# A change to a kernel

A Trainium2 kernel in raw Bass. Each change is traced through the code before it is run; then its result is given, and at the end why.

## The reference

~~~python
import numpy as np
import jax
import jax.numpy as jnp
def _softmax(x, axis=-1):
    return jax.nn.softmax(x, axis=axis)
def _gelu(x):
    return jax.nn.gelu(x, approximate=True)
def _silu(x):
    return jax.nn.silu(x)
def _sigmoid(x):
    return jax.nn.sigmoid(x)
def _layernorm(x, axis=-1, eps=1e-05):
    m = jnp.mean(x, axis=axis, keepdims=True)
    v = jnp.var(x, axis=axis, keepdims=True)
    return (x - m) / jnp.sqrt(v + eps)
def _scatter_add(tgt, idx, src, axis=0):
    return tgt.at[idx].add(src)
def _segment_sum(src, seg, n):
    return jax.ops.segment_sum(src, seg, n)
kernel_name = 'mk_gnn_preln_d2_gnn_r64_0d249e'
def setup_inputs(seed: int=0):
    np.random.seed(seed)
    _w = jnp.asarray
    def _rec_inputs():
        import jax
        import jax.numpy as jnp
        _gk = jax.random.key(seed)
        x = -0.000202 + 1 * jax.random.normal(jax.random.fold_in(_gk, 1), (50000, 64), jnp.float32)
        src = jax.random.randint(jax.random.fold_in(_gk, 2), (25000,), 0, 50000, jnp.int32)
        dst = jax.random.randint(jax.random.fold_in(_gk, 3), (25000,), 0, 50000, jnp.int32)
        _o = jnp.argsort(dst, stable=True)
        src = src[_o]
        dst = dst[_o]
        edge_attr_64 = 0.000268479 + 0.999861 * jax.random.normal(jax.random.fold_in(_gk, 11), (25000, 64), jnp.float32)
        edge_weight = jax.random.uniform(jax.random.fold_in(_gk, 13), (25000,), jnp.float32, 0.0, 0.999995)
        return (x, src, dst, edge_attr_64, edge_weight)
    x, src, dst, edge_attr_64, edge_weight = _rec_inputs()
    def _L0_gnn_setup():
        import jax, jax.numpy as jnp
        import numpy as np
        N_NODES = 100000
        N_EDGES = 25000
        DIM = 64
        key = jax.random.key(seed)
        ks = jax.random.split(key, 5)
        x = jax.random.normal(ks[0], (N_NODES, DIM), dtype=jnp.float32)
        edge_index = jax.random.randint(ks[1], (2, N_EDGES), 0, N_NODES, dtype=jnp.int64)
        scale = 1.0 / np.sqrt(DIM)
        W1 = jax.random.normal(ks[2], (DIM, DIM), dtype=jnp.float32) * scale
        b1 = jnp.zeros((DIM,), dtype=jnp.float32)
        W2 = jax.random.normal(ks[3], (DIM, DIM), dtype=jnp.float32) * scale
        b2 = jnp.zeros((DIM,), dtype=jnp.float32)
        return {'x': x, 'edge_index': edge_index, 'W1': W1, 'b1': b1, 'W2': W2, 'b2': b2}
    _L0_gnn_all = _L0_gnn_setup()
    _L0_gnn_in = {k: v for k, v in _L0_gnn_all.items() if k in ('W1', 'b1', 'W2', 'b2')}
    del _L0_gnn_all
    def _L1_gnn_setup():
        import jax, jax.numpy as jnp
        import numpy as np
        N, E, HID, HEADS, KHOPS = (10000, 2500, 64, 8, 3)
        D = HID // HEADS
        key = jax.random.key(seed)
        ks = jax.random.split(key, 8)
        s = 1.0 / np.sqrt(HID)
        return {'x': jax.random.normal(ks[0], (N, HID), jnp.float32), 'edge_index': jax.random.randint(ks[1], (2, E), 0, N), 'edge_feature': jax.random.normal(ks[2], (E, HID), jnp.float32), 'edge_weight': jax.random.uniform(ks[3], (E,), jnp.float32), 'Wq': jax.random.normal(ks[4], (HID, HID), jnp.float32) * s, 'bq': jnp.zeros((HID,), jnp.float32), 'Wk': jax.random.normal(ks[5], (HID, HID), jnp.float32) * s, 'bk': jnp.zeros((HID,), jnp.float32), 'Wv': jax.random.normal(ks[6], (HID, HID), jnp.float32) * s, 'bv': jnp.zeros((HID,), jnp.float32), 'hopwise': jnp.ones((KHOPS + 1,), jnp.float32)}
    _L1_gnn_all = _L1_gnn_setup()
    _L1_gnn_in = {k: v for k, v in _L1_gnn_all.items() if k in ('Wq', 'bq', 'Wk', 'bk', 'Wv', 'bv', 'hopwise')}
    del _L1_gnn_all
    return {'x': x, 'src': src, 'dst': dst, 'edge_attr_64': edge_attr_64, 'edge_weight': edge_weight, 'L0_gnn_W1': _L0_gnn_in['W1'], 'L0_gnn_b1': _L0_gnn_in['b1'], 'L0_gnn_W2': _L0_gnn_in['W2'], 'L0_gnn_b2': _L0_gnn_in['b2'], 'L1_gnn_Wq': _L1_gnn_in['Wq'], 'L1_gnn_bq': _L1_gnn_in['bq'], 'L1_gnn_Wk': _L1_gnn_in['Wk'], 'L1_gnn_bk': _L1_gnn_in['bk'], 'L1_gnn_Wv': _L1_gnn_in['Wv'], 'L1_gnn_bv': _L1_gnn_in['bv'], 'L1_gnn_hopwise': _L1_gnn_in['hopwise']}
def reference(x, src, dst, edge_attr_64, edge_weight, L0_gnn_W1, L0_gnn_b1, L0_gnn_W2, L0_gnn_b2, L1_gnn_Wq, L1_gnn_bq, L1_gnn_Wk, L1_gnn_bk, L1_gnn_Wv, L1_gnn_bv, L1_gnn_hopwise):
    import jax
    import jax.numpy as jnp
    def _L0_gnn_ref(x, edge_index, W1, b1, W2, b2):
        import jax, jax.numpy as jnp
        import numpy as np
        N_NODES = 100000
        N_EDGES = 25000
        DIM = 64
        src, dst = (edge_index[0], edge_index[1])
        msg = jax.nn.relu(x[src])
        agg = jax.ops.segment_sum(msg, dst, num_segments=x.shape[0])
        h = (1.0 + 0.0) * x + agg
        h = jax.nn.relu(h @ W1 + b1) @ W2 + b2
        return jax.nn.relu(h)
    def _L1_gnn_ref(x, edge_index, edge_feature, edge_weight, Wq, bq, Wk, bk, Wv, bv, hopwise):
        import jax, jax.numpy as jnp
        import numpy as np
        N, E, HID, HEADS, KHOPS = (10000, 2500, 64, 8, 3)
        D = HID // HEADS
        n = x.shape[0]
        row, col = (edge_index[0], edge_index[1])
        deg = jax.ops.segment_sum(jnp.ones_like(edge_weight), col, num_segments=n)
        deg_inv = jnp.where(deg > 0, deg ** (-0.5), 0.0)
        norm = deg_inv[row] * deg_inv[col] * edge_weight
        Q = jax.nn.relu(x @ Wq + bq).reshape(n, HEADS, D)
        K = (x @ Wk + bk).reshape(n, HEADS, D)
        V = (x @ Wv + bv).reshape(n, HEADS, D)
        ef = edge_feature.reshape(-1, HEADS, D)
        hidden = V * hopwise[0]
        sqrt_d = jnp.sqrt(jnp.asarray(D, x.dtype))
        for hop in range(KHOPS):
            if hop == 0:
                Kj = jax.nn.relu(K[row] + ef)
                msg = norm[:, None, None, None] * jnp.einsum('ehi,ehj->ehij', Kj, V[row])
                M = jax.ops.segment_sum(msg, col, num_segments=n)
                K = jax.ops.segment_sum(norm[:, None, None] * Kj, col, num_segments=n)
            else:
                M = jax.ops.segment_sum(norm[:, None, None, None] * M[row], col, num_segments=n)
                K = jax.ops.segment_sum(norm[:, None, None] * K[row], col, num_segments=n)
            H = jnp.einsum('nhi,nhij->nhj', Q, M)
            nrm = jnp.sqrt(jnp.sum((H / sqrt_d) ** 2, axis=-1))
            H = H / jnp.maximum(jnp.ones_like(nrm), nrm)[..., None]
            hidden = hidden + hopwise[hop + 1] * H
        return hidden.reshape(n, HEADS * D)
    edge_index = jnp.stack([src, dst])
    h = jnp.maximum(_layernorm(x, axis=-1), 0.0)
    x = x + _L0_gnn_ref(h, edge_index, L0_gnn_W1, L0_gnn_b1, L0_gnn_W2, L0_gnn_b2)
    h = jnp.maximum(_layernorm(x, axis=-1), 0.0)
    x = x + _L1_gnn_ref(h, edge_index, edge_attr_64, edge_weight, L1_gnn_Wq, L1_gnn_bq, L1_gnn_Wk, L1_gnn_bk, L1_gnn_Wv, L1_gnn_bv, L1_gnn_hopwise)
    return x
_drawn_inputs = setup_inputs
def setup_inputs(seed=0):
    import zlib
    import numpy as np
    out = dict(_drawn_inputs(seed))
    spreads = {'L0_gnn_b1': (0.0, 0.1),
     'L0_gnn_b2': (0.0, 0.1),
     'L1_gnn_bq': (0.0, 0.549),
     'L1_gnn_bk': (0.0, 0.8),
     'L1_gnn_bv': (0.0, 0.1),
     'L1_gnn_hopwise': (1.0, 0.582)}
    factors = {}
    for name, (base, spread) in spreads.items():
        noise = np.random.default_rng([zlib.crc32(name.encode()), seed]).standard_normal(out[name].shape)
        drawn = base * np.exp(spread * noise) if base else spread * noise
        out[name] = jnp.asarray(drawn.astype(out[name].dtype))
    for name, factor in factors.items():
        out[name] = (out[name] * factor).astype(out[name].dtype)
    return out
~~~

## The kernel

This version passes the check below. Parts that the changes do not touch are left out, as marked.

~~~python
from contextlib import ExitStack
import numpy as np
import concourse.bass as bass
from concourse import mybir
F32 = mybir.dt.float32
BF16 = mybir.dt.bfloat16
I32 = mybir.dt.int32
U32 = mybir.dt.uint32
ALU = mybir.AluOpType
ACT = mybir.ActivationFunctionType
AX = mybir.AxisListType
P = 128
N = 50000
E = 25000
D = 64
HEADS, HD = 8, 8
MW = HEADS * HD * HD
HOPS = 3
# ... lines 19 to 27 left out
NG = 25
GSTEP = (N - NT * P) // (NG - 1)
HT = NT // 2
ET = T // NG
EH = ET // 2
UNITS = 2 * NG
R = 4
W = EH * D
X_STEPS = 9
def here(m):
    return not isinstance(m, int) or 0 <= m < UNITS
def wait(eng, sem, value):
    if not isinstance(value, int) or value > 0:
        eng.wait_ge(sem, value)
def passed(eng, sem, value, note):
    if not isinstance(value, int) or value > 0:
        eng.wait_ge(sem, value)
        eng.sem_inc(note, 1)
def turns(eng, body, behind, ring=2):
    lead = -(-(behind + ring) // ring)
    for m in range(lead * ring):
        body(m, m % ring)
    with eng.Fori(lead, UNITS // ring) as i:
        for b in range(ring):
            body(ring * i + b, b)
    for m in range(UNITS // ring * ring, UNITS + behind):
        body(m, m % ring)
def before_unit(m, b, count):
    return (m - b) * (count // R)
def with_unit(m, b, count):
    return (m - b + R) * (count // R)
def units_in(b):
    return len(range(b, UNITS, R))
class Chain:
    def __init__(self, eng, sem, m, steps):
        self.eng, self.sem, self.base, self.steps, self.n = eng, sem, m * steps, steps, 0
    def step(self, ins):
        ins.then_inc(self.sem, 1)
        self.n += 1
        assert self.n <= self.steps
    def wait(self, ago=0):
        wait(self.eng, self.sem, self.base + self.n - ago)
def edge_cols(m):
    return bass.ds(m * EH, EH)
def norm_stats(ch, varred, q, n, rows, squares, between=None):
    vec = ch.eng
# ... lines 74 to 94 left out
    vec = ch.eng
# ... lines 96 to 99 left out
def gnn(nc, x, src, dst, edge_attr, edge_weight, W1, b1, W2, b2, Wq, bq, Wk, bk, Wv, bv, hopwise,
        mats, slots, out):
    dram = {
# ... lines 103 to 105 left out
        "xd": nc.dram_tensor("x_of_dst", (P, T, D), F32, kind="Internal").ap(),
# ... lines 107 to 109 left out
    with ExitStack() as ctx:
        def sb(name, shape, dt=F32):
            return ctx.enter_context(nc.sbuf_tensor(name, shape, dt))
        s = {"used_semaphores": []}
        s["row_in"] = [ctx.enter_context(nc.semaphore(f"row_in{k}")) for k in range(2 * R)]
        s["ident"] = sb("ident", [P, P])
# ... lines 116 to 119 left out
        s["Wkv"] = sb("Wkv_bias", [D + 1, 2 * D])
# ... lines 121 to 125 left out
        s["hop"] = sb("hop_factors", [P, HOPS + 1])
        s["carry"] = sb("carry", [P, P])
        s["carryT"] = sb("carryT", [P, P])
        s["same"] = sb("same_as_before", [P, T])
# ... lines 130 to 132 left out
        s["acc_end"] = sb("state_of_last_column", [P, MW])
# ... lines 134 to 138 left out
        s["dst_out"] = sb("dst_for_output", [P, T], I32)
# ... lines 140 to 142 left out
        s["wn"] = sb("norm_hop12", [P, T])
# ... lines 144 to 152 left out
        s["Q"] = sb("queries", [P, T, D])
# ... lines 154 to 162 left out
def prepare(nc, s, src, dst, edge_weight, W1, b1, W2, b2, Wq, bq, Wk, bk, Wv, bv, hopwise, mats,
            slots):
    with ExitStack() as ctx:
        def sb(name, shape, dt=F32):
            return ctx.enter_context(nc.sbuf_tensor(name, shape, dt))
        def sem(name):
            return used(s, ctx.enter_context(nc.semaphore(name)))
# ... lines 170 to 240 left out
            def step(ins):
                ins.then_inc(v, 1)
                n[0] += 1
                vec.wait_ge(v, n[0])
            dstt = dstf
            step(vec.tensor_copy(dstt[:, :], s["dst"][:, 0:T]))
            step(vec.tensor_scalar(s["wn"][:, :], s["w"][:, :], 0.0, None, ALU.mult))
# ... lines 248 to 257 left out
            step(vec.tensor_scalar(s["same"][:, 1:T], dif[:, 0:T - 1], -1.0, 1.0, ALU.mult, ALU.add))
# ... lines 259 to 272 left out
            step(vec.tensor_copy(s["dst_out"][:, :], tmp[:, :]))
# ... lines 274 to 280 left out
            step(vec.tensor_scalar(brow[:, 1, :], brow[:, 1, :], s["hop"][0:3, 0:1], None, ALU.mult))
# ... lines 282 to 285 left out
                step(vec.scalar_tensor_tensor(parts[:, :, :], rest[:, :, :], s["ident"][0:3, k:k + 1],
                                              parts[:, :, :], ALU.mult, ALU.add))
# ... lines 288 to 293 left out
def nodes_and_gathers(nc, s, dram, x, out):
    with ExitStack() as ctx:
        def sb(name, shape, dt=F32):
            return ctx.enter_context(nc.sbuf_tensor(name, shape, dt))
        def ps(name):
            return ctx.enter_context(nc.psum_tensor(name, [P, HT * D], F32))
        def sem(name):
            return used(s, ctx.enter_context(nc.semaphore(name)))
# ... lines 302 to 315 left out
        x_in, stored, dst_kept = (sems(n) for n in ("x_in", "stored", "dst_kept"))
# ... lines 317 to 328 left out
        note_p, note_s, zeroed = sem("note_pool"), sem("note_sync"), sem("zeroed")
# ... lines 330 to 382 left out
        def _(act):
            def norm_rows(c, tiles):
                for k in tiles:
                    ins = act.activation(h1[c][:, k, :], x1[c][:, k, :], ACT.Relu,
                                         bias=st2[c][:, 5, k:k + 1], scale=st2[c][:, 4, k:k + 1])
                return ins
            def body(n, b):
# ... lines 390 to 409 left out
                if here(m):
                    act.wait_ge(scaled, m + 1)
                    for k in range(EH):
                        ins = act.activation(s["AG"][:, bass.ds(m * EH + k + 1, 1), 0:D], gs[c][:, k:k + 1, :],
# ... lines 414 to 438 left out
        def _(ten):
            def turn(pt, what, done):
                for k in range(HT // 2):
                    ins = ten.transpose(pt[:, k * P:(k + 1) * P], what[:, 2 * k:2 * k + 2, :], s["ident"][:, :])
                ins.then_inc(done, 1)
            def rows_out(pb, lhs, w, bias, done):
                ten.matmul(pb[:, :], s["ones3"][:, :], repeated(bias, HT // 2), start=True, stop=False,
                           skip_group_check=True)
                for k in range(HT // 2):
                    ins = ten.matmul(pb[:, k * P:(k + 1) * P], lhs[:, k * P:(k + 1) * P], w[:, :],
# ... lines 449 to 474 left out
        def _(vec):
# ... lines 476 to 482 left out
            def body(n, b):
# ... lines 484 to 495 left out
                if here(m):
                    vec.wait_ge(src_normed, m + 1)
                    sums = Chain(vec, v_sums, m, EH)
                    def join(k):
                        t = m * EH + k
                        now = s["AG"][:, bass.ds(t + 1, 1), :]
                        sums.wait()
                        sums.step(vec.scalar_tensor_tensor(now, s["AG"][:, bass.ds(t, 1), :],
                                                           s["same"][:, bass.ds(t, 1)], now, ALU.mult, ALU.add))
# ... lines 505 to 508 left out
                if here(m):
# ... lines 510 to 512 left out
                    ch = Chain(vec, v_z, m, 1)
# ... lines 514 to 540 left out
def complete_sums(nc, s):
    with ExitStack() as ctx:
# ... lines 543 to 552 left out
        def _(vec):
# ... lines 554 to 558 left out
            for f in range(AW):
                col = s["AG"][:, T:0:-1, f]
                vec.tensor_tensor_scan(col, s["notlast"][:, ::-1], col, 0.0, ALU.mult, ALU.add).then_inc(v, 1)
            vec.wait_ge(pe, 2)
            vec.tensor_copy(s["fix"][:, 1, :], pc[:, P:P + AW]).then_inc(v, 1)
def edge_mlp(nc, s, dram):
    with ExitStack() as ctx:
        def sb(name, shape, dt=F32):
            return ctx.enter_context(nc.sbuf_tensor(f"m_{name}", shape, dt))
        def ring(name, shape, dt=F32):
            return [sb(f"{name}{b}", shape, dt) for b in range(R)]
        def sem(name):
            return used(s, ctx.enter_context(nc.semaphore(f"m_{name}")))
        def sems(name):
            return [sem(f"{name}{b}") for b in range(R)]
        def ps(name):
            return ctx.enter_context(nc.psum_tensor(f"mp_{name}", [P, 512], F32))
# ... lines 576 to 581 left out
        ix = ring("dst_now", [P, EH], I32)
# ... lines 583 to 593 left out
        note_p, note_s, note_a, note_t = sem("note_p"), sem("note_s"), sem("note_a"), sem("note_t")
# ... lines 595 to 597 left out
        def _(sync):
            def load(n, b):
                passed(sync, x1_done, n - R + 1, note_s)
                sync.dma_start(xd[b][:, :, :], dram["xd"][:, edge_cols(n), :]).then_inc(x_in[b], 16)
            def body(n, b):
# ... lines 603 to 605 left out
                if here(m):
                    passed(sync, hid_done, m + 1, note_s)
                    sync.dma_start(dram["base"][:, edge_cols(m), :], hid[c][:, :, :]).then_inc(kept[c], 16)
            load(0, 0)
            turns(sync, body, 5, R)
            for b in range(R):
                sync.wait_ge(kept[b], 16 * units_in(b))
        @block.gpsimd
        def _(pool):
# ... lines 615 to 625 left out
            for b in range(R):
                pool.wait_ge(scattered[b], 16 * EH * units_in(b))
        @block.scalar
        def _(act):
            def body(n, b):
# ... lines 631 to 642 left out
                if here(m):
                    act.wait_ge(mm1, m + 1)
                    act.activation(a1[:, :], pa[:, 0:W], ACT.Relu, bias=s["b1"][:, 0:1]).then_inc(relued, 1)
                m, c = n - 4, (b - 4) % R
                if here(m):
                    act.wait_ge(scaled2, m + 1)
                    for k in range(EH):
                        ins = act.activation(h1[c][:, k, :], x1[c][:, k, :], ACT.Relu,
                                             bias=st2[c][:, 5, k:k + 1], scale=st2[c][:, 4, k:k + 1])
                    ins.then_inc(normed2, 1)
# ... lines 653 to 657 left out
                if here(m):
                    act.wait_ge(scaled, m + 1)
                    for k in range(EH):
                        ins = act.activation(h0[c][:, k, :], xd[c][:, k, :], ACT.Relu,
                                             bias=st[c][:, 5, k:k + 1], scale=st[c][:, 4, k:k + 1])
                    ins.then_inc(normed, 1)
# ... lines 664 to 667 left out
                if here(m):
                    passed(act, ends_set, 3 * m + 3, note_a)
                    passed(act, mm3, m + 1, note_a)
                    for k in range(EH):
                        ins = act.activation(s["Q"][:, bass.ds(m * EH + k, 1), :],
                                             pb2[c % 2][:, k * 2 * D + D:(k + 1) * 2 * D].unsqueeze(1), ACT.Relu,
                                             scale=tab[c][:, k, D:D + 1])
                    ins.then_inc(q_done, 1)
# ... lines 676 to 682 left out
        def _(ten):
            def body(n, b):
# ... lines 685 to 690 left out
                if here(m):
                    ten.wait_ge(copied2, m + 1)
                    wait(ten, hid_done, m - 1)
                    for k in range(EH):
                        ins = ten.matmul(pb2[c % 2][:, k * 2 * D:(k + 1) * 2 * D], hT2[:, k * P:(k + 1) * P],
                                         s["Wvq"][:, :], start=True, stop=True)
                    ins.then_inc(mm3, 1)
                m = n - 2
                if here(m):
                    ten.wait_ge(relued, m + 1)
                    wait(ten, x1_done, m)
                    ten.matmul(pb1[:, 0:W], s["ones3"][:, :], repeated(s["b23"], EH // 2), start=True, stop=False,
                               skip_group_check=True)
                    for k in range(EH // 2):
                        ins = ten.matmul(pb1[:, k * P:(k + 1) * P], a1[:, k * P:(k + 1) * P], s["W2"][:, :],
                                         start=False, stop=(k == EH // 2 - 1), skip_group_check=True)
                    ins.then_inc(mm2, 1)
                m, c = n - 4, (b - 4) % R
                if here(m):
                    passed(ten, normed2, m + 1, note_t)
                    passed(ten, copied2, m, note_t)
                    for k in range(EH):
                        ins = ten.transpose(pt2[0:D, k * P:(k + 1) * P], h1[c][:, k, :], s["ident"][:, :])
                    ins.then_inc(turned2, 1)
                m, c = n - 1, (b - 1) % R
                if here(m):
                    ten.wait_ge(summed, m + 1)
                    wait(ten, copied1, m)
                    for k in range(EH // 2):
                        ins = ten.transpose(pt1[:, k * P:(k + 1) * P], h0[c][:, 2 * k:2 * k + 2, :], s["ident"][:, :])
                    ins.then_inc(turned1, 1)
# ... lines 722 to 724 left out
        def _(vec):
            def flat(t):
                return t[:, :, :].rearrange("p j f -> p (j f)")
            def body(n, b):
                m, c = n - 3, (b - 3) % R
                if here(m):
                    def table_part(k):
                        if k == 0:
                            wait(vec, scattered[c], before_unit(m, c, 16 * EH))
                            vec.tensor_copy(tab[c][:, :, D], st[c][:, 4, EH:S2]).then_inc(ends_set, 1)
                        elif k == 1:
                            vec.tensor_copy(tab[c][:, :, D + 1], s["slots"][:, edge_cols(m)]).then_inc(ends_set, 1)
                        elif k == 2:
                            vec.tensor_copy(ix[c][:, :], s["dst_end"][:, edge_cols(m)]).then_inc(ends_set, 1)
# ... lines 739 to 741 left out
                if here(n):
# ... lines 743 to 760 left out
                    ch = Chain(vec, v_norm, n, 6)
# ... lines 762 to 771 left out
                if here(m):
                    vec.wait_ge(mm2, m + 1)
                    vec.scalar_tensor_tensor(flat(x1[c]), pb1[:, 0:W], 0.0, flat(xd[c]),
                                             ALU.max, ALU.add).then_inc(x1_done, 1)
                m, c = n - 1, (b - 1) % R
                if here(m):
                    vec.wait_ge(normed, m + 1)
                    vec.tensor_tensor(h0[c][:, :, :], h0[c][:, :, :], s["AG"][:, bass.ds(m * EH + 1, EH), 0:D],
                                      ALU.add).then_inc(summed, 1)
# ... lines 781 to 784 left out
                if here(m):
                    vec.wait_ge(q_done, m + 1)
                    wait(vec, kept[c], before_unit(m, c, 16))
                    vec.tensor_tensor(hid[c][:, :, :], pb2[c % 2][:, :].rearrange("p (j f) -> p j f", f=2 * D)[:, :, 0:D],
                                      x1[c][:, :, :], ALU.add).then_inc(hid_done, 1)
# ... lines 790 to 792 left out
            vec.memset(hT2[D:D + 1, :], 1.0).then_inc(ones_set, 1)
            turns(vec, body, 5, R)
def ihj(ap):
    return ap.rearrange("p (h i j) -> p h i j", h=HEADS, i=HD)
def over_j(ap):
    return ap.rearrange("p (h i) -> p h i", i=HD).unsqueeze(3).to_broadcast([P, HEADS, HD, HD])
def over_i(ap):
    return ap.rearrange("p (h j) -> p h j", j=HD).unsqueeze(2).to_broadcast([P, HEADS, HD, HD])
def state_rows(dram_t, m):
    return dram_t[bass.ds(m * (EH * P), EH * P), :].rearrange("(j p) f -> p j f", p=P)
def hop_zero(nc, s, dram, edge_attr, retired):
    with ExitStack() as ctx:
        def sb(name, shape, dt=F32):
            return ctx.enter_context(nc.sbuf_tensor(f"z_{name}", shape, dt))
        def two(name, shape, dt=F32):
            return [sb(f"{name}{b}", shape, dt) for b in range(2)]
        def sem(name):
            return ctx.enter_context(nc.semaphore(f"z_{name}"))
# ... lines 811 to 824 stand in the diff
        block = ctx.enter_context(nc.Block())
        ef_rows = edge_attr.rearrange("(p t) f -> p t f", t=T)
        @block.sync
# ... lines 828 to 834 stand in the diff
                if here(m):
                    passed(sync, g_done, m + 1, note_s)
                    sync.dma_start(dram["g"][0][:, edge_cols(m), :], g[o][:, :, :]).then_inc(g_kept[o], 16)
                    passed(sync, acc_done, EH * (m + 1), note_s)
                    sync.dma_start(state_rows(dram["M0"], m), acc[o][:, :, :]).then_inc(stored[o], 16)
            sync.wait_ge(zeroed, 1)
            turns(sync, body, 2)
            for b in range(2):
                sync.wait_ge(stored[b], 16 * NG)
                sync.wait_ge(g_kept[b], 16 * NG)
        @block.gpsimd
        def _(pool):
            for old in retired:
                pool.sem_clear(old)
            top = pool.to_reg(N - 1)
            def body(n, b):
                passed(pool, idx_set, n + 1, note_p)
                for k in range(EH):
                    pool.indirect_dma_start(
                        out=tg[b][0:EP, k, :], out_offset=None, in_=dram["table"],
                        in_offset=bass.IndirectOffsetOnAxis(ap=ix[b][0:EP, k:k + 1], axis=0),
                        bounds_check=top, oob_is_err=False).then_inc(row_in[b], 16)
            turns(pool, body, 0)
# ... lines 858 to 863 stand in the diff
                    ins = ten.transpose(pt[0:D, k * P:(k + 1) * P], tg[b][:, k, 0:D], s["ident"][:, :])
                ins.then_inc(turned, 1)
# ... lines 866 to 884 stand in the diff
                ins.then_inc(v_done, 1)
            turns(act, body, 0)
        @block.vector
        def _(vec):
            def set_index(m, b):
                vec.tensor_copy(ix[b][:, :], s["src"][:, edge_cols(m)]).then_inc(idx_set, 1)
            def outer(m, o, ch, k):
                ch.step(vec.tensor_tensor(ihj(pr[k][:, :]), over_j(kj[o][:, k, :]), over_i(vs[o][:, k, :]), ALU.mult))
            def join(m, o, ch, k, steps_ago):
                before = acc[o][:, k - 1, :] if k else acc[1 - o][:, EH - 1, :]
                wait(vec, acc_done, EH * m + k)
                ch.wait(steps_ago)
                vec.scalar_tensor_tensor(acc[o][:, k, :], before, s["same"][:, bass.ds(m * EH + k, 1)], pr[k][:, :],
                                         ALU.mult, ALU.add).then_inc(acc_done, 1)
            def body(n, b):
# ... lines 900 to 923 stand in the diff
                    vec.tensor_tensor(wn[b][:, :], s["w"][:, edge_cols(n)], tg[b][:, :, D], ALU.mult).then_inc(wn_set, 1)
                    ch2.step(vec.tensor_copy(s["sidx"][:, edge_cols(n)], tg[b][:, :, D + 1]))
                if here(m):
                    join(m, o, ch, 1, 0)
                if here(n):
                    vec.wait_ge(wn_set, n + 1)
# ... lines 930 to 947 stand in the diff
                vec.memset(tg[b][:, :, :], 0.0)
                vec.memset(ef[b][:, :, :], 0.0)
                set_index(b, b)
            vec.drain().then_inc(zeroed, 1)
            vec.wait_ge(zeroed, 1)
            turns(vec, body, 1)
            vec.wait_ge(acc_done, T)
            vec.tensor_copy(s["acc_end"][:, :], acc[1][:, EH - 1, :]).then_inc(ended, 1)
def hop_next(nc, s, dram, hop):
    keep = hop < HOPS - 1
    with ExitStack() as ctx:
        def sb(name, shape, dt=F32):
            return ctx.enter_context(nc.sbuf_tensor(f"n{hop}_{name}", shape, dt))
        def two(name, shape, dt=F32):
            return [sb(f"{name}{b}", shape, dt) for b in range(2)]
        def sem(name):
# ... lines 964 to 976 stand in the diff
        block = ctx.enter_context(nc.Block())
        @block.sync
        def _(sync):
# ... lines 980 to 994 stand in the diff
            top = pool.to_reg(SLOTS - 1)
            def body(n, b):
                passed(pool, idx_set, n + 1, note_p)
                passed(pool, multiplied, EH * (n - R + 1), note_p)
                if keep:
                    passed(pool, acc_done, EH * (n - R + 1), note_p)
                for k in range(EH):
                    pool.indirect_dma_start(
                        out=mg[b][0:EP, k, :], out_offset=None, in_=dram[f"M{hop - 1}"],
                        in_offset=bass.IndirectOffsetOnAxis(ap=ix[b][0:EP, k:k + 1], axis=0),
                        bounds_check=top, oob_is_err=False).then_inc(row_in[b], 16)
            turns(pool, body, 0, R)
        @block.scalar
        def _(act):
            def body(n, b):
                if here(n):
                    act.wait_ge(row_in[b], rows_in(n, b))
                    for k in range(EH):
                        act.activation(mg[b][:, k:k + 1, :], mg[b][:, k:k + 1, :], ACT.Copy,
                                       scale=s["wn"][:, bass.ds(n * EH + k, 1)]).then_inc(weighted, 1)
                m, o, c = n - 2, b % 2, (b - 2) % R
                if here(m):
                    act.wait_ge(headed, m + 1)
                    wait(act, g_kept[o], 8 * (m - o))
                    if not keep:
                        act.wait_ge(extra, EH * (m + 1))
                    act.activation(g[o][:, :, :].rearrange("p t f -> p (t f)"), pg[c][:, 0:W], ACT.Copy).then_inc(g_done, 1)
            turns(act, body, 2, R)
        @block.tensor
        def _(ten):
            def body(n, b):
                ten.wait_ge(multiplied, EH * (n + 1))
                wait(ten, g_done, n - R + 1)
                for r in range(HD):
                    part = pr[b % 2][:, :, :].rearrange("p t (h i j) -> p (t h) i j", h=HEADS, i=HD)[:, :, r, :]
                    ins = ten.matmul(pg[b][:, 0:W].rearrange("p (c j) -> p c j", j=HD), s["ident"][:, :], part,
                                     start=(r == 0), stop=(r == HD - 1))
                ins.then_inc(headed, 1)
            turns(ten, body, 0, R)
        @block.vector
        def _(vec):
            def set_index(m, b):
                vec.tensor_copy(ix[b][:, :], s["sidx"][:, edge_cols(m)]).then_inc(idx_set, 1)
            def body(n, b):
                if here(n):
# ... lines 1040 to 1053 stand in the diff
                            over_j(s["Q"][:, bass.ds(t, 1), :].rearrange("p t f -> p (t f)")),
                            ALU.mult).then_inc(multiplied, 1)
                        if k == 0 and here(n + 3):
                            set_index(n + 3, (b + 3) % R)
                m, o = n - 1, (b - 1) % R
                if not keep and here(m):
                    vec.wait_ge(headed, m + 1)
                    for k in range(EH):
                        wait(vec, extra, EH * m + k)
                        gx = s["gx"][:, hop, :]
# ... lines 1064 to 1070 stand in the diff
                    vec.wait_ge(zeroed, R + keep)
                if b < R - 1:
                    set_index(b, b)
# ... lines 1074 to 1080 stand in the diff
            return ctx.enter_context(nc.sbuf_tensor(f"e{hop}_{name}", shape, dt))
        def sem(name):
            return ctx.enter_context(nc.semaphore(f"e{hop}_{name}"))
        row, prod = sb("first_state", [P, MW]), sb("first_product", [P, MW])
        pc = ctx.enter_context(nc.psum_tensor(f"e{hop}_carry", [P, 512], F32))
        carried, got, fixed, put, v, zeroed = (sem("carried"), sem("got"), sem("fixed"), sem("put"), sem("steps"),
                                               sem("zeroed"))
        block = ctx.enter_context(nc.Block())
        @block.tensor
        def _(ten):
            ten.matmul(pc[:, :], s["carry"][:, :], s["acc_end"][:, :], start=True, stop=True).then_inc(carried, 1)
        @block.gpsimd
        def _(pool):
            top = pool.to_reg(SLOTS - 1)
            slot = bass.IndirectOffsetOnAxis(ap=s["slot_x"][0:EP, 0:1], axis=0)
            pool.wait_ge(zeroed, 1)
            pool.indirect_dma_start(out=row[0:EP, :], out_offset=None, in_=dram[f"M{hop}"], in_offset=slot,
                                    bounds_check=top, oob_is_err=False).then_inc(got, 16)
            pool.wait_ge(fixed, 1)
            pool.indirect_dma_start(out=dram[f"M{hop}"], out_offset=slot, in_=row[0:EP, :], in_offset=None,
                                    bounds_check=top, oob_is_err=False).then_inc(put, 16)
            pool.wait_ge(put, 16)
        @block.vector
        def _(vec):
            vec.memset(row[:, :], 0.0).then_inc(zeroed, 1)
            vec.wait_ge(carried, 1)
            vec.wait_ge(got, 16)
            vec.wait_ge(zeroed, 1)
            vec.tensor_tensor(row[:, :], row[:, :], pc[:, :], ALU.add).then_inc(fixed, 1)
            vec.wait_ge(fixed, 1)
            vec.tensor_tensor(ihj(prod[:, :]), ihj(row[:, :]), over_j(s["Q"][:, 0, :]), ALU.mult).then_inc(v, 1)
            vec.wait_ge(v, 1)
            vec.tensor_reduce(s["gx"][:, hop, :], prod[:, :].rearrange("p (h i j) -> p h j i", h=HEADS, i=HD),
                              AX.X, ALU.add).then_inc(v, 1)
def write_out(nc, s, dram, out):
    with ExitStack() as ctx:
        def sb(name, shape, dt=F32):
            return ctx.enter_context(nc.sbuf_tensor(f"o_{name}", shape, dt))
        def ring(name, shape, dt=F32):
            return [sb(f"{name}{b}", shape, dt) for b in range(R)]
        def sem(name):
            return ctx.enter_context(nc.semaphore(f"o_{name}"))
        NH = HOPS * EH * HEADS
        XH = HOPS * HEADS
        base, gg, sq = ring("base", [P, EH, D]), ring("g", [P, HOPS, EH, D]), ring("squares", [P, NH, HD])
        q, row, ix = ring("norms", [P, 4, NH]), ring("rows", [P, EH, D]), ring("dst", [P, EH], I32)
        fac = sb("factors", [P, NH])
        xs, xq, xf = sb("x_squares", [P, XH, HD]), sb("x_norms", [P, 4, XH]), sb("x_factors", [P, XH])
        psr = [ctx.enter_context(nc.psum_tensor(f"o_p_rows{b}", [P, 512], F32)) for b in range(2)]
        pc = ctx.enter_context(nc.psum_tensor("o_carry", [P, 512], F32))
        loaded, base_in, put = ([sem(f"{n}{b}") for b in range(R)] for n in ("loaded", "base_in", "put"))
        chained, squared, clamped, rooted, scaled, added = (sem("chained"), sem("squared"), sem("clamped"),
                                                            sem("rooted"), sem("scaled"), sem("added"))
        rows_set, idx_set, steps, reduced = sem("rows_set"), sem("idx_set"), sem("steps"), sem("reduced")
        note_p, note_s = sem("note_p"), sem("note_s")
# ... lines 1136 to 1138 left out
        def _(sync):
            def body(n, b):
                passed(sync, scaled, n - R + 1, note_s)
                passed(sync, chained, EH * (n - R + 1) + 1, note_s)
                for k in range(HOPS):
                    sync.dma_start(gg[b][:, k, :, :], dram["g"][k][:, edge_cols(n), :]).then_inc(loaded[b], 16)
                passed(sync, added, n - R + 1, note_s)
                sync.dma_start(base[b][:, :, :], dram["base"][:, edge_cols(n), :]).then_inc(base_in[b], 16)
# ... lines 1147 to 1149 left out
        def _(pool):
            top = pool.to_reg(N - 1)
            def body(m, b):
                passed(pool, rows_set, m + 1, note_p)
                passed(pool, idx_set, m + 1, note_p)
                for k in range(EH):
                    pool.indirect_dma_start(
                        out=out, out_offset=bass.IndirectOffsetOnAxis(ap=ix[b][0:EP, k:k + 1], axis=0),
                        in_=row[b][0:EP, k, :], in_offset=None,
                        bounds_check=top, oob_is_err=False).then_inc(put[b], 16)
# ... lines 1160 to 1164 left out
            for b in range(R):
                pool.wait_ge(put[b], 16 * EH * units_in(b))
            pool.wait_ge(x_put, 16)
        @block.scalar
        def _(act):
            def body(n, b):
# ... lines 1171 to 1175 left out
                if here(m):
                    act.wait_ge(added, m + 1)
                    wait(act, put[c], before_unit(m, c, 16 * EH))
# ... lines 1179 to 1190 left out
        def _(ten):
            def body(m, b):
# ... lines 1193 to 1197 left out
                for k in range(HOPS):
                    ins = ten.matmul(psr[b % 2][:, 0:W], s["ident"][:, :],
                                     sq[b][:, :, :].rearrange("p (k c) j -> p k (c j)", k=HOPS)[:, k, :],
                                     start=False, stop=(k == HOPS - 1))
                ins.then_inc(added, 1)
# ... lines 1203 to 1207 left out
        def _(vec):
            def body(n, b):
                if here(n):
                    vec.wait_ge(loaded[b], with_unit(n, b, 16 * HOPS))
                def chain(k):
                    if here(n):
                        before = gg[b][:, :, k - 1, :] if k else gg[(b - 1) % R][:, :, EH - 1, :]
                        wait(vec, chained, EH * n + k)
                        vec.scalar_tensor_tensor(gg[b][:, :, k, :], before, s["same"][:, bass.ds(n * EH + k, 1)],
                                                 gg[b][:, :, k, :], ALU.mult, ALU.add).then_inc(chained, 1)
                chain(0)
                m, c = n - 2, (b - 2) % R
                if here(m):
                    vec.wait_ge(rooted, m + 1)
                    old = Chain(vec, steps, m, 2)
                    old.step(vec.reciprocal(q[c][:, 2, :], q[c][:, 1, :]))
                chain(1)
                if here(m):
                    old.wait()
                    old.step(vec.tensor_tensor(q[c][:, 3, :], q[c][:, 2, :], fac[:, :], ALU.mult))
                m2, c2 = n - 1, (b - 1) % R
                if here(m2):
                    vec.wait_ge(squared, m2 + 1)
                    vec.tensor_reduce(q[c2][:, 2, :], sq[c2][:, :, :], AX.X, ALU.add).then_inc(reduced, 1)
                chain(2)
                if here(m):
                    old.wait()
                    vec.tensor_tensor(sq[c][:, :, :], gg[c][:, :, :, :].rearrange("p k t (h j) -> p (k t h) j", j=HD),
                                      q[c][:, 3, :].unsqueeze(2).to_broadcast([P, NH, HD]), ALU.mult).then_inc(scaled, 1)
                if here(m2):
# ... lines 1238 to 1246 stand in the diff
                factor = s["hop"][:, k + 1:k + 2]
                vec.tensor_copy(fac[:, c], factor.to_broadcast([P, EH * HEADS])).then_inc(prep, 1)
                vec.tensor_copy(xf[:, k * HEADS:(k + 1) * HEADS], factor.to_broadcast([P, HEADS])).then_inc(prep, 1)
            vec.wait_ge(prep, 1 + 2 * HOPS)
            turns(vec, body, 2, R)
            n = [0]
            def step(ins):
                ins.then_inc(x_steps, 1)
                n[0] += 1
                vec.wait_ge(x_steps, n[0])
            gx = s["gx"][:, HOPS - 1, :]
            vec.wait_ge(x_pe, 1)
            step(vec.tensor_tensor(gx, gx, pc[:, 0:D], ALU.add))
            vec.wait_ge(x_act, 1)
            step(vec.tensor_reduce(xq[:, 2, :], xs[:, :, :], AX.X, ALU.add))
            step(vec.tensor_scalar(xq[:, 0, :], xq[:, 2, :], 1.0 / HD, 1.0, ALU.mult, ALU.max))
            vec.wait_ge(x_act, 2)
            step(vec.reciprocal(xq[:, 2, :], xq[:, 1, :]))
            step(vec.tensor_tensor(xq[:, 3, :], xq[:, 2, :], xf[:, :], ALU.mult))
            step(vec.tensor_tensor(xs[:, :, :], s["gx"][:, :, :].rearrange("p k (h j) -> p (k h) j", j=HD),
                                   xq[:, 3, :].unsqueeze(2).to_broadcast([P, XH, HD]), ALU.mult))
            for k in range(HOPS):
                step(vec.tensor_tensor(s["xbase"][:, :], s["xbase"][:, :],
                                       xs[:, k * HEADS:(k + 1) * HEADS, :].rearrange("p c j -> p (c j)"), ALU.add))
# ... lines 1271 to 1291 left out
~~~

## The check

Each version is built for the chip and then run in the instruction-level simulator with its race detector on. The run must end, and the outputs must be finite and agree with the reference within bounds. A version can fail by a data race, a semaphore race, a deadlock, NaN or inf, wrong values, a read of memory that it has not written, or a refusal by the build. The simulator fills memory that was never written with NaN and refuses most reads of bytes that still belong to an earlier tile. The race detector takes semaphore waits and drains, with what follows from them, as order. Queue order serves between TensorE's matmuls and transposes, except in the row-tile case below; on another engine it does not order a compute instruction's write after an earlier compute instruction's read, whatever the distance. It also counts as data races, when nothing orders them, two engines on one PSUM bank and 32-partition quadrant, reads included; two matmuls from different row tiles of one tiling mode into one bank and quadrant; and two Pool instructions in which different Q7 cores both read or both write the same 16 partitions, the cores being counted from each operand's start partition. A wait on an engine's compute instruction covers its earlier compute instructions. Most reads of SBUF or PSUM bytes last written under another tensor's name are refused, padding included.

## Change 1, to the kernel above

~~~diff
--- before.py
+++ after.py
@@ -811,14 +811,16 @@
         tg, ef = two("table", [P, EH, TW]), two("edge", [P, EH, D])
         hT = sb("turned_and_ones", [D + 1, EH * P])
         kj, vs, kq, g = (two(n, [P, EH, D]) for n in ("kj", "v", "kq", "g"))
-        sc, wn, ix = two("s", [P, EH * HEADS]), two("wn", [P, EH]), two("src_now", [P, EH], I32)
+        wn, ix = two("wn", [P, EH]), two("src_now", [P, EH], I32)
         pr, acc = [sb(f"outer{k}", [P, MW]) for k in range(EH)], two("acc", [P, EH, MW])
         pt = ctx.enter_context(nc.psum_tensor("z_p_turned", [P, 512], F32))
         pk = [ctx.enter_context(nc.psum_tensor(f"z_p_kv{b}", [P, 512], F32)) for b in range(2)]
+        ps = [ctx.enter_context(nc.psum_tensor(f"z_p_scores{b}", [P, 512], F32)) for b in range(2)]
         row_in, ef_in, stored, g_kept = ([sem(f"{n}{b}") for b in range(2)]
                                          for n in ("row_in", "ef_in", "stored", "g_kept"))
         idx_set, turned, copied, kv = sem("idx_set"), sem("turned_"), sem("copied"), sem("kv")
-        wn_set, k_sum, v_done, k_done = sem("wn_set"), sem("k_sum"), sem("v_done"), sem("k_done")
+        wn_set, v_done, k_done, kq_set, scored = (sem("wn_set"), sem("v_done"), sem("k_done"), sem("kq_set"),
+                                                  sem("scored"))
         acc_done, g_done, v, v2, zeroed = sem("acc_done"), sem("g_done"), sem("steps"), sem("steps2"), sem("zeroed")
         note_p, note_s, note_t = sem("note_p"), sem("note_s"), sem("note_t")
         ended = sem("ended")
@@ -828,7 +830,7 @@
         def _(sync):
             def body(n, b):
                 if here(n):
-                    passed(sync, k_sum, n - 1, note_s)
+                    passed(sync, kv, n - 1, note_s)
                     for p0, p1 in ((0, 112), (112, EP)):
                         sync.dma_start(ef[b][p0:p1, :, :], ef_rows[p0:p1, edge_cols(n), :]).then_inc(ef_in[b], 16)
                 m, o = n - 2, b
@@ -858,6 +860,18 @@
         @block.tensor
         def _(ten):
             def body(n, b):
+                if here(n):
+                    keys_and_values(n, b)
+                m, o = n - 1, 1 - b
+                if here(m):
+                    ten.wait_ge(kq_set, m + 1)
+                    wait(ten, g_done, m - 1)
+                    for i in range(HD):
+                        ins = ten.matmul(ps[o][:, 0:EH * HEADS], s["ident"][:, :],
+                                         kq[o][:, :, :].rearrange("p t (h i) -> p (t h) i", i=HD)[:, :, i],
+                                         start=(i == 0), stop=(i == HD - 1))
+                    ins.then_inc(scored, 1)
+            def keys_and_values(n, b):
                 passed(ten, row_in[b], 8 * EH * (n - b + 2), note_t)
                 passed(ten, copied, n, note_t)
                 for k in range(EH):
@@ -866,19 +880,23 @@
                 wait(ten, v_done, n - 1)
                 ten.wait_ge(copied, n + 1)
                 for k in range(EH):
-                    ins = ten.matmul(pk[b][:, k * P:(k + 1) * P], hT[:, k * P:(k + 1) * P],
-                                     s["Wkv"][:, :], start=True, stop=True)
-                ins.then_inc(kv, 1)
+                    ten.matmul(pk[b][:, k * P:(k + 1) * P], hT[:, k * P:(k + 1) * P],
+                               s["Wkv"][:, :], start=True, stop=False, skip_group_check=True)
+                ten.wait_ge(ef_in[b], 16 * (n - b + 2))
+                ten.matmul(pk[b][:, :].rearrange("p (j f) -> p j f", f=2 * D)[:, :, 0:D], s["ident"][:, :],
+                           ef[b][:, :, :], start=False, stop=True, skip_group_check=True).then_inc(kv, 1)
             ten.wait_ge(zeroed, 1)
-            turns(ten, body, 0)
+            turns(ten, body, 1)
         @block.scalar
         def _(act):
             def body(n, b):
                 act.wait_ge(turned, n + 1)
                 act.activation(hT[0:D, :], pt[0:D, :], ACT.Copy).then_inc(copied, 1)
-                act.wait_ge(k_sum, n + 1)
+                act.wait_ge(kv, n + 1)
                 wait(act, acc_done, EH * (n - 1))
-                act.activation(kj[b][:, :, :], kj[b][:, :, :], ACT.Relu).then_inc(k_done, 1)
+                act.activation(kj[b][:, :, :], pk[b][:, :].rearrange("p (j f) -> p j f", f=2 * D)[:, :, 0:D],
+                               ACT.Relu).then_inc(k_done, 1)
+                act.wait_ge(wn_set, n + 1)
                 for k in range(EH):
                     ins = act.activation(vs[b][:, k, :], pk[b][:, (2 * k + 1) * D:(2 * k + 2) * D], ACT.Copy,
                                          scale=wn[b][:, k:k + 1])
@@ -900,24 +918,15 @@
                 o = 1 - b
                 m = n - 1
                 if here(m):
-                    ch = Chain(vec, v, m, 2 + EH)
+                    ch = Chain(vec, v, m, EH)
                     vec.wait_ge(k_done, m + 1)
-                    ch.step(vec.tensor_tensor(kq[o][:, :, :], kj[o][:, :, :], s["Q"][:, edge_cols(m), :], ALU.mult))
+                    vec.tensor_tensor(kq[o][:, :, :], kj[o][:, :, :], s["Q"][:, edge_cols(m), :],
+                                      ALU.mult).then_inc(kq_set, 1)
                     vec.wait_ge(v_done, m + 1)
                     outer(m, o, ch, 0)
-                    ch.wait(1)
-                    ch.step(vec.tensor_reduce(sc[o][:, :], kq[o][:, :, :].rearrange("p t (h i) -> p (t h) i", i=HD),
-                                              AX.X, ALU.add))
+                    outer(m, o, ch, 1)
                     wait(vec, stored[o], 8 * (m - o))
-                    wait(vec, g_kept[o], 8 * (m - o))
                     join(m, o, ch, 0, 1)
-                    ch.wait()
-                    vec.tensor_tensor(
-                        g[o][:, :, :].rearrange("p t (h j) -> p t h j", j=HD),
-                        vs[o][:, :, :].rearrange("p t (h j) -> p t h j", j=HD),
-                        sc[o][:, :].rearrange("p (t h) -> p t h", h=HEADS).unsqueeze(3).to_broadcast([P, EH, HEADS, HD]),
-                        ALU.mult).then_inc(g_done, 1)
-                    outer(m, o, ch, 1)
                 if here(n):
                     ch2 = Chain(vec, v2, n, 2)
                     vec.wait_ge(row_in[b], 8 * EH * (n - b + 2))
@@ -930,18 +939,22 @@
                     ch2.step(vec.tensor_tensor(s["wn"][:, edge_cols(n)], wn[b][:, :], tg[b][:, :, D], ALU.mult))
                 if here(m):
                     outer(m, o, ch, 2)
+                    outer(m, o, ch, 3)
+                    join(m, o, ch, 2, 1)
+                    vec.wait_ge(scored, m + 1)
+                    wait(vec, g_kept[o], 8 * (m - o))
+                    vec.tensor_tensor(
+                        g[o][:, :, :].rearrange("p t (h j) -> p t h j", j=HD),
+                        vs[o][:, :, :].rearrange("p t (h j) -> p t h j", j=HD),
+                        ps[o][:, 0:EH * HEADS].rearrange("p (t h) -> p t h", h=HEADS).unsqueeze(3).to_broadcast(
+                            [P, EH, HEADS, HD]),
+                        ALU.mult).then_inc(g_done, 1)
+                    join(m, o, ch, 3, 0)
                 if here(n):
                     vec.wait_ge(kv, n + 1)
                     if here(n + 2):
                         ch2.wait()
                         set_index(n + 2, b)
-                    vec.wait_ge(ef_in[b], 16 * (n - b + 2))
-                    vec.tensor_tensor(kj[b][:, :, :], pk[b][:, :].rearrange("p (j f) -> p j f", f=2 * D)[:, :, 0:D],
-                                      ef[b][:, :, :], ALU.add).then_inc(k_sum, 1)
-                if here(m):
-                    join(m, o, ch, 2, 0)
-                    outer(m, o, ch, 3)
-                    join(m, o, ch, 3, 0)
             vec.memset(hT[D:D + 1, :], 1.0)
             vec.memset(acc[1][:, EH - 1, :], 0.0)
             for b in range(2):
@@ -964,13 +977,14 @@
             return ctx.enter_context(nc.semaphore(f"n{hop}_{name}"))
         mg = [sb(f"state{b}", [P, EH, MW]) for b in range(R)]
         pr = two("product", [P, EH, MW])
-        acc = two("acc", [P, EH, MW]) if keep else None
+        acc = [sb(f"acc{b}", [P, EH, MW]) for b in range(R)] if keep else None
         g, ix = two("g", [P, EH, D]), [sb(f"slot_now{b}", [P, EH], I32) for b in range(R)]
         pg = [ctx.enter_context(nc.psum_tensor(f"n{hop}_heads{b}", [P, 512], F32)) for b in range(R)]
         row_in = s["row_in"]
         def rows_in(n, b):
             return 16 * EH * units_in(b) * hop + with_unit(n, b, 16 * EH)
-        stored, g_kept = ([sem(f"{n}{b}") for b in range(2)] for n in ("stored", "g_kept"))
+        stored = [sem(f"stored{b}") for b in range(R)] if keep else None
+        g_kept = [sem(f"g_kept{b}") for b in range(2)]
         idx_set, weighted, multiplied, headed = sem("idx_set"), sem("weighted"), sem("multiplied"), sem("headed")
         acc_done, g_done, zeroed, note_p, note_s = sem("acc_done"), sem("g_done"), sem("zeroed"), sem("note_p"), sem("note_s")
         extra, note_a, ended = sem("extra"), sem("note_a"), sem("ended")
@@ -980,15 +994,15 @@
             def body(n, b):
                 if keep and here(n):
                     passed(sync, acc_done, EH * (n + 1), note_s)
-                    sync.dma_start(state_rows(dram[f"M{hop}"], n), acc[b % 2][:, :, :]).then_inc(stored[b % 2], 16)
+                    sync.dma_start(state_rows(dram[f"M{hop}"], n), acc[b][:, :, :]).then_inc(stored[b], 16)
                 m, o = n - 2, b % 2
                 if here(m):
                     passed(sync, g_done, m + 1, note_s)
                     sync.dma_start(dram["g"][hop][:, edge_cols(m), :], g[o][:, :, :]).then_inc(g_kept[o], 16)
             turns(sync, body, 2, R)
+            for b in range(R if keep else 0):
+                sync.wait_ge(stored[b], 16 * units_in(b))
             for b in range(2):
-                if keep:
-                    sync.wait_ge(stored[b], 16 * NG)
                 sync.wait_ge(g_kept[b], 16 * NG)
         @block.gpsimd
         def _(pool):
@@ -1040,14 +1054,14 @@
                     wait(vec, headed, n - 1)
                     h = b % 2
                     if keep:
-                        wait(vec, stored[h], 8 * (n - h))
+                        wait(vec, stored[b], before_unit(n, b, 16))
                     for k in range(EH):
                         t = n * EH + k
                         vec.wait_ge(weighted, EH * n + k + 1)
                         if keep:
-                            before = acc[h][:, k - 1, :] if k else acc[1 - h][:, EH - 1, :]
+                            before = acc[b][:, k - 1, :] if k else acc[(b - 1) % R][:, EH - 1, :]
                             wait(vec, acc_done, EH * n + k)
-                            vec.scalar_tensor_tensor(acc[h][:, k, :], before, s["same"][:, bass.ds(t, 1)],
+                            vec.scalar_tensor_tensor(acc[b][:, k, :], before, s["same"][:, bass.ds(t, 1)],
                                                      mg[b][:, k, :], ALU.mult, ALU.add).then_inc(acc_done, 1)
                         vec.tensor_tensor(
                             ihj(pr[h][:, k, :]), ihj(mg[b][:, k, :]),
@@ -1064,7 +1078,7 @@
                         vec.scalar_tensor_tensor(gx, pg[o][:, k * D:(k + 1) * D], s["first"][:, bass.ds(m * EH + k, 1)],
                                                  gx, ALU.mult, ALU.add).then_inc(extra, 1)
             if keep:
-                vec.memset(acc[1][:, EH - 1, :], 0.0).then_inc(zeroed, 1)
+                vec.memset(acc[R - 1][:, EH - 1, :], 0.0).then_inc(zeroed, 1)
             for b in range(R):
                 vec.memset(mg[b][:, :, :], 0.0).then_inc(zeroed, 1)
                 if b == R - 1:
@@ -1074,7 +1088,7 @@
             turns(vec, body, 1, R)
             if keep:
                 vec.wait_ge(acc_done, T)
-                vec.tensor_copy(s["acc_end"][:, :], acc[1][:, EH - 1, :]).then_inc(ended, 1)
+                vec.tensor_copy(s["acc_end"][:, :], acc[(UNITS - 1) % R][:, EH - 1, :]).then_inc(ended, 1)
 def hop_end(nc, s, dram, hop):
     with ExitStack() as ctx:
         def sb(name, shape, dt=F32):
@@ -1238,9 +1252,9 @@
                     vec.wait_ge(reduced, m2 + 1)
                     vec.tensor_scalar(q[c2][:, 0, :], q[c2][:, 2, :], 1.0 / HD, 1.0, ALU.mult, ALU.max).then_inc(clamped, 1)
                 chain(3)
-                if here(n):
-                    wait(vec, put[b], before_unit(n, b, 16 * EH))
-                    vec.tensor_copy(ix[b][:, :], s["dst_out"][:, edge_cols(n)]).then_inc(idx_set, 1)
+                if here(m):
+                    wait(vec, put[c], before_unit(m, c, 16 * EH))
+                    vec.tensor_copy(ix[c][:, :], s["dst_out"][:, edge_cols(m)]).then_inc(idx_set, 1)
             vec.memset(gg[R - 1][:, :, EH - 1, :], 0.0).then_inc(prep, 1)
             for k in range(HOPS):
                 c = slice(k * EH * HEADS, (k + 1) * EH * HEADS)
~~~

### Trace

1. Hunks in order.
- `hop_zero` allocations: `sc` and `k_sum` go; PSUM `ps[0..1]` and semaphores `kq_set`, `scored` come.
- Sync: the `ef[b]` load waits on `kv` instead of `k_sum`.
- Tensor: score matmuls from `kq[o]` into `ps[o]`; the `Wkv` matmuls into `pk[b]` get `stop=False`; an identity matmul adds `ef[b]` with `start=False`; `turns` behind 1.
- Scalar: Relu reads `pk[b]` into `kj[b]` after `kv`; new wait on `wn_set`.
- Vector: chain length `EH`; `outer` and `join` reordered; `g` reads `ps[o]`; the `kj` add and its `ef_in` wait go.
- `hop_next`: `acc` and `stored` become rings of R = 4.
- `write_out`: the `ix` copy moves from unit n to unit m = n-2.

2. Constants. `chain(0)` to `chain(3)` and `pt[0:D, k * P:(k + 1) * P]` over 512 columns give EH = 4. UNITS = 50, so T = 25·8 = 200 and W = 256. `pk[b]` is [128, 512] fp32, 2 KiB a partition, exactly one bank. PSUM in `hop_zero`: `pt`, two `pk`, two `ps`, five banks of eight. That fits, unless an outer scope holds four banks; none is printed.

3. Does the `ef` matmul add onto the keys in all four blocks? The loop is `ten.matmul(pk[b][:, k * P:(k + 1) * P], ..., start=True, stop=False, skip_group_check=True)` for k = 0..3. The Trainium skill, "PSUM — Partial Sum Buffer", states that a matmul with `first_mm` clears the written-bits of the whole 2 KiB bank on the quadrants it writes, leaves the data, and that a later matmul without the flag overwrites where the bit is clear. The stationary operand `hT[:, k*P:(k+1)*P]` has 128 columns, so each matmul writes all four quadrants.
- k = 0: bank cleared, bits set on columns 0–127.
- k = 1: bank cleared again, bits set on 128–255 only.
- k = 2: bits on 256–383 only.
- k = 3: bits on 384–511 only.

The `ef` matmul has `start=False` and writes `[:, :, 0:D]` of blocks of 128: columns 0–63, 128–191, 256–319, 384–447. Only 384–447 have the bit set. For k = 3 the result is K + ef. For k = 0, 1, 2 the matmul overwrites, and the result is ef alone. Relu then yields `kj = relu(ef)` for three of every four edge columns, in every unit from 0 to 49. `kj` feeds `outer` and `kq`, hence `M0` and all three hops. K has order 1 with a `bk` spread of 0.8, so the loss is large. The V columns keep their data. The old code used `start=True, stop=True` with nothing accumulating afterwards, which is why the repeated clears did no harm there. This is a wrong-value fault on every schedule, and finite.

4. Does the build refuse it earlier? Both matmuls carry `skip_group_check=True`, the flag that `rows_out` uses for several matmuls in one bank. The output has 256 fp32 elements in one bank, the moving operand `ef[b]` is fp32 SBUF with 256 columns, and the stationary `s["ident"]` is fp32. The score matmul writes 32 columns from a moving view with step 8, a proper group with `start=(i == 0)`, `stop=(i == HD - 1)`. The `g` multiply has one PSUM input. No printed line breaks an operand rule.

5. `ef[b]`. The load for unit n waits `kv >= n - 1`, which is unit n-2's increment, now attached to the matmul that reads `ef[b]`. The read waits `ef_in[b] >= 16 * (n - b + 2)`: n = 0 gives 32, n = 2 gives 64, n = 49 (b = 1) gives 800 = 25·32, two DMAs per unit. Partitions from EP upward are covered by `vec.memset(ef[b][:, :, :], 0.0)`, and both sync and tensor wait on `zeroed`. Ordered both ways.

6. `pk[b]`. Vector no longer touches it; only Tensor and Scalar do. Tensor writes after `wait(ten, v_done, n - 1)`, unit n-2's last Scalar read, which covers the earlier Relu. Scalar reads after `kv >= n + 1`. No bank conflict remains.

7. `kj[b]` and `vs[b]` overwrites. Scalar waits `acc_done >= EH * (n - 1)`: for n = 2 that is 4, the `join(0, 0, ch, 3, 0)`. In the new order the `kq` multiply, all four `outer` calls and the `g` multiply precede that join on Vector, so the wait covers every reader. The `wn[b]` read now has `act.wait_ge(wn_set, n + 1)`, replacing the order that `k_sum` gave. The `wn[b]` write in body n follows `vec.wait_ge(v_done, m + 1)`, which covers unit n-2's read.

8. `kq[o]`, `ps[o]`, `g[o]`. The score matmuls for m wait `kq_set >= m + 1` and `g_done >= m - 1`, unit m-2's read of `ps[o]`. Vector rewrites `kq[o]` for m+2 after it waited `scored >= m + 1` in an earlier body. `g[o]` waits `g_kept[o] >= 8 * (m - o)`: m = 2 gives 16, one store. All three close on those waits.

9. Chain counts. Steps: outer 0, outer 1, outer 2, outer 3, four per unit, matching `EH`. `join(..., 0, 1)` waits base+1, `join(..., 1, 0)` base+2, `join(..., 2, 1)` base+3, `join(..., 3, 0)` base+4; each is its own outer. Is `pr[k]` rewritten before the previous join read it? Outer 0 of m follows `v_done >= m + 1`, and Scalar had waited only for unit m-2's joins. But the previous body's join 3 waited `acc_done >= EH*(m-1) + 3`, covering joins 0–2. Outer 3 of m follows join 0 of m, which waited `acc_done >= EH * m`. The reuse is ordered.

10. `tg[b]`. The gather waits `idx_set >= n + 1`; `set_index(n + 2, b)` still follows `vec.wait_ge(kv, n + 1)` and `ch2.wait()`, so the transposes and Vector reads are done.

11. A cycle? Tensor body n needs `copied` n+1, `v_done` n-1, `kq_set` n. Scalar body n-1 needs `kv` n, `wn_set` n, `acc_done` EH(n-2). Vector body n sets `kq_set` n first, then waits `scored` n, given at the end of Tensor body n. That body needs `copied` n+1, from Scalar body n, after `wn_set` n from Vector body n-1. `row_in` for n needs `set_index` from Vector body n-2. Each wait points to an earlier body. With behind 1, `turns` runs 0–3, 4–49 and 50, where only the scores of unit 49 issue.

12. `hop_next`. `before_unit(n, b, 16)` = 4(n-b): n = 4 gives 16, n = 49 (b = 1) gives 192, twelve earlier stores. Unit 0 reads `acc[3][:, 3, :]`, the memset slot. The last unit lies in `acc[49 % 4]` = `acc[1]`. Final waits are 208, 208, 192, 192. `acc` grows by two tiles of 4·512·4 = 8 KiB; the SBUF total cannot be formed from the printed lines.

13. `write_out`. `idx_set` reaches m+1 in body m+2; Vector has behind 2, so it reaches 50. `put[c]` for unit m-4 depends on earlier bodies alone, and Pool waits `idx_set >= m + 1` before reading `ix`. Sound.

14. Weighing. The synchronisation closes at every changed access, and no cycle appears. A space refusal in `hop_next` is possible but unsupported. The overwrite of step 3 is certain, since the simulator follows the written-bits. The forecast is a run that ends with finite outputs that miss the reference.

Verdict before the run: it gives wrong values (chance of passing: 4 in 100).

### Result

The version gave wrong values.

~~~text
output 0 (50000, 64): relative error 7.068e-02 (under 2e-2 is asked for); farthest at (18531, 44): -2.3770501613616943 for -9.143945693969727
~~~

## Trying a fix

Step 3 found this fault: only the last key block keeps its bits, so 7.068e-02, and -2.377 for -9.144 at (18531, 44) of output 0, fit keys lost from three columns in four. Only the first `Wkv` matmul may clear the bank.

~~~diff
--- before.py
+++ after.py
@@ -882,5 +882,5 @@
                 for k in range(EH):
                     ten.matmul(pk[b][:, k * P:(k + 1) * P], hT[:, k * P:(k + 1) * P],
-                               s["Wkv"][:, :], start=True, stop=False, skip_group_check=True)
+                               s["Wkv"][:, :], start=(k == 0), stop=False, skip_group_check=True)
                 ten.wait_ge(ef_in[b], 16 * (n - b + 2))
                 ten.matmul(pk[b][:, :].rearrange("p (j f) -> p j f", f=2 * D)[:, :, 0:D], s["ident"][:, :],
~~~

Block 0 clears the bank over all four quadrants; blocks 1 to 3 find clear bits on their own columns, overwrite and set them, so the `ef` matmul adds to every key block. No wait, count or space total moves. The failing run already reached the comparison, which speaks against a race, deadlock or space refusal. A second wrong value hidden under the first is the remaining risk, and a small one. Chance of passing: 95 in 100.

The patched version passed the check.

The run confirms the diagnosis and the forecast: with the bank cleared once per unit the outputs agree with the reference. The patch cures the fault and gives up nothing of the change; the edge add stays on TensorE. The remaining hunks were checked only together, so none is proven alone, and the patched version was not run on a chip.

## Why change 1 failed

The rule is the one of the Trainium skill, "PSUM — Partial Sum Buffer", that step 3 applies: `first_mm` clears the bits of a whole bank on the quadrants written, and a later matmul without it adds only where a bit is set.

The earlier kernel also had `start=True` four times, but Vector added `ef`, so no matmul accumulated afterwards. By the skill page a chip would give wrong numbers too, without an error.

The trace in hindsight. The forecast was right. Step 3 decided it, by the real cause; its column ranges recount correctly.

Step 11 closes with a false sentence, "Each wait points to an earlier body": Tensor body n waits for `copied` n+1 from Scalar body n and for `kq_set` n from Vector body n, and Vector body n waits for `scored` n from Tensor body n. Its conclusion holds, because inside one body number `kq_set` n and `copied` n+1 come before `scored` n and depend on nothing later.

Step 2 left open whether an outer scope holds PSUM banks, step 12 left the SBUF total open, and step 4 rested on builder checks that are not printed; the version built and ran, which settles those doubts. The orderings of steps 5 to 13 stand unchanged in the patched version, and the check accepts them.

To carry over. When an add moves into a `start=False` matmul over a PSUM bank that several matmuls fill, track the written-bits column by column: each `start=True` clears the whole bank on its quadrants, so none may come between a matmul's write and the `start=False` matmul that must add to it on the same bank and quadrant. Here that leaves the flag to the first `Wkv` matmul alone.
